# Sampled-softmax loss kernel: index clamping into padded tables, gather semaphores, bias and weight staging, mask split, PE fill work and a softplus tail

A Trainium2 kernel in raw Bass, reviewed for correctness before it was run.

## The reference

~~~python
import numpy as np
import jax
import jax.numpy as jnp
def _softmax(x, axis=-1):
    return jax.nn.softmax(x, axis=axis)
def _gelu(x):
    return jax.nn.gelu(x, approximate=True)
def _silu(x):
    return jax.nn.silu(x)
def _sigmoid(x):
    return jax.nn.sigmoid(x)
def _layernorm(x, axis=-1, eps=1e-05):
    m = jnp.mean(x, axis=axis, keepdims=True)
    v = jnp.var(x, axis=axis, keepdims=True)
    return (x - m) / jnp.sqrt(v + eps)
def _scatter_add(tgt, idx, src, axis=0):
    return tgt.at[idx].add(src)
def _segment_sum(src, seg, n):
    return jax.ops.segment_sum(src, seg, n)
kernel_name = 'mk_rec_standalone_d1_rec_r8_748985'
def setup_inputs(seed: int=0):
    np.random.seed(seed)
    _w = jnp.asarray
    def _rec_inputs():
        import jax
        import jax.numpy as jnp
        _rk = jax.random.key(seed)
        r_movie_id = jax.random.randint(jax.random.fold_in(_rk, 1), (2048, 1), 145, 999883, jnp.int32)
        r_target_movie_id = jax.random.randint(jax.random.fold_in(_rk, 2), (2048, 1), 238, 999973, jnp.int32)
        return (r_movie_id, r_target_movie_id)
    r_movie_id, r_target_movie_id = _rec_inputs()
    def _L0_rec_setup():
        import jax, jax.numpy as jnp
        import numpy as np
        VOCAB = 125000
        EMBED = 64
        BATCH = 1024
        NUM_SAMPLED = 1024
        NEG_INF = -1000000000.0
        def _log_uniform_expected_count(ids, num_sampled, range_max):
            idsf = ids.astype(jnp.float32)
            p = (jnp.log(idsf + 2.0) - jnp.log(idsf + 1.0)) / jnp.log(float(range_max) + 1.0)
            return -jnp.expm1(num_sampled * jnp.log1p(-p))
        key = jax.random.key(seed)
        k1, k2, k3, k4, k5, k6 = jax.random.split(key, 6)
        movie_id = jax.random.randint(k1, (BATCH, 1), 0, VOCAB, dtype=jnp.int32)
        target_movie_id = jax.random.randint(k2, (BATCH, 1), 0, VOCAB, dtype=jnp.int32)
        sampled_ids = jax.random.randint(k3, (NUM_SAMPLED,), 0, VOCAB, dtype=jnp.int32)
        front_emb = jax.random.normal(k4, (VOCAB, EMBED), dtype=jnp.float32) * 0.05
        after_emb = jax.random.normal(k5, (VOCAB, EMBED), dtype=jnp.float32) * 0.05
        after_bias = jax.random.normal(k6, (VOCAB,), dtype=jnp.float32) * 0.05
        return {'movie_id': movie_id, 'target_movie_id': target_movie_id, 'sampled_ids': sampled_ids, 'front_emb': front_emb, 'after_emb': after_emb, 'after_bias': after_bias}
    _L0_rec_all = _L0_rec_setup()
    _L0_rec_in = {k: v for k, v in _L0_rec_all.items() if k in ('sampled_ids', 'front_emb', 'after_emb', 'after_bias')}
    del _L0_rec_all
    return {'r_movie_id': r_movie_id, 'r_target_movie_id': r_target_movie_id, 'L0_rec_sampled_ids': _L0_rec_in['sampled_ids'], 'L0_rec_front_emb': _L0_rec_in['front_emb'], 'L0_rec_after_emb': _L0_rec_in['after_emb'], 'L0_rec_after_bias': _L0_rec_in['after_bias']}
def reference(r_movie_id, r_target_movie_id, L0_rec_sampled_ids, L0_rec_front_emb, L0_rec_after_emb, L0_rec_after_bias):
    import jax
    import jax.numpy as jnp
    def _L0_rec_ref(movie_id, target_movie_id, sampled_ids, front_emb, after_emb, after_bias):
        import jax, jax.numpy as jnp
        import numpy as np
        VOCAB = 125000
        EMBED = 64
        BATCH = 1024
        NUM_SAMPLED = 1024
        NEG_INF = -1000000000.0
        def _log_uniform_expected_count(ids, num_sampled, range_max):
            idsf = ids.astype(jnp.float32)
            p = (jnp.log(idsf + 2.0) - jnp.log(idsf + 1.0)) / jnp.log(float(range_max) + 1.0)
            return -jnp.expm1(num_sampled * jnp.log1p(-p))
        inputs = front_emb[movie_id[:, 0]]
        labels = target_movie_id[:, 0]
        true_w = after_emb[labels]
        true_b = after_bias[labels]
        samp_w = after_emb[sampled_ids]
        samp_b = after_bias[sampled_ids]
        true_logits = jnp.sum(inputs * true_w, axis=-1) + true_b
        sampled_logits = jnp.einsum('bd,sd->bs', inputs, samp_w) + samp_b
        true_logits = true_logits - jnp.log(_log_uniform_expected_count(labels, NUM_SAMPLED, VOCAB))
        sampled_logits = sampled_logits - jnp.log(_log_uniform_expected_count(sampled_ids, NUM_SAMPLED, VOCAB))[None, :]
        hits = sampled_ids[None, :] == labels[:, None]
        sampled_logits = jnp.where(hits, sampled_logits + NEG_INF, sampled_logits)
        logits = jnp.concatenate([true_logits[:, None], sampled_logits], axis=1)
        loss = jax.nn.logsumexp(logits, axis=1) - logits[:, 0]
        return loss
    y = _L0_rec_ref(r_movie_id, r_target_movie_id, L0_rec_sampled_ids, L0_rec_front_emb, L0_rec_after_emb, L0_rec_after_bias)
    return y
_drawn_inputs = setup_inputs
def setup_inputs(seed=0):
    import zlib
    import numpy as np
    out = dict(_drawn_inputs(seed))
    spreads = {}
    factors = {'L0_rec_front_emb': 8.0, 'L0_rec_after_emb': 8.0, 'L0_rec_after_bias': 7.005}
    for name, (base, spread) in spreads.items():
        noise = np.random.default_rng([zlib.crc32(name.encode()), seed]).standard_normal(out[name].shape)
        drawn = base * np.exp(spread * noise) if base else spread * noise
        out[name] = jnp.asarray(drawn.astype(out[name].dtype))
    for name, factor in factors.items():
        out[name] = (out[name] * factor).astype(out[name].dtype)
    return out
~~~

## The kernel before

This version passed the check below.

~~~python
import math
import numpy as np
import concourse.bass as bass
from concourse import mybir
from concourse.alu_op_type import AluOpType as ALU
from contextlib import ExitStack
P = 128
VOCAB = 125000
EMBED = 64
AUG = EMBED + 1
SAMPLES = 1024
BATCH = 2048
SAMPLE_TILES = SAMPLES // P
TILES = BATCH // P
NEG_INF = -1e9
BANK = 512
SLOTS = 3
QUARTERS = 4
T_SEMS = 4
CORR = SAMPLE_TILES + TILES
X_GROUPS = [(0, 1), (1, 2)] + [(t, t + 2) for t in range(2, TILES, 2)]
ACT_MASKS = (0, 2, 4, 6, 8, 10, 12, 13, 15)
SQRT_HALF = 0.70710677
LOG_P = (0.070376836, -0.1151461, 0.116769984)
LOG_Q = (-0.12420141, 0.14249323, -0.16668057)
LOG_R = (0.20000714, -0.24999994, 0.3333333)
LN2_LOW, LN2_HIGH = -0.00021219444, 0.6933594
def log_uniform_loss(nc, ids, sample_row, front, after, front_last, after_last, out):
    f32, f32r, i32 = mybir.dt.float32, mybir.dt.float32r, mybir.dt.int32
    ACT = mybir.ActivationFunctionType
    ctx = ExitStack()
    with ctx:
        def sb(name, shape, dt=f32):
            return ctx.enter_context(nc.sbuf_tensor(name, shape, dt))
        def sem(name):
            return ctx.enter_context(nc.semaphore(name))
        LAB = SAMPLE_TILES
        MOV = SAMPLE_TILES + TILES
        COLS = MOV + TILES
        id_cols = sb("id_cols", [P, COLS], i32)
        wrap = sb("wrap", [P, COLS])
        wrapped = sb("wrapped", [P, COLS])
        rows = sb("rows", [P, COLS], i32)
        label = sb("label", [P, TILES])
        neg_label = sb("neg_label", [P, TILES])
        sample_ids = sb("sample_ids", [P, SAMPLES], i32)
        ident = sb("ident", [P, P])
        big = sb("big", [P, 1])
        ln_big = sb("ln_big", [P, 1])
        w_rows = sb("w_rows", [P, SAMPLE_TILES, AUG])
        x_rows = sb("x_rows", [P, TILES, AUG])
        t_rows = sb("t_rows", [P, TILES, AUG])
        wT_high = sb("wT_high", [P, SAMPLES], f32r)
        wT_low = sb("wT_low", [P, SAMPLES], f32r)
        xT = sb("xT", [P, BATCH], f32r)
        b_cols = sb("b_cols", [P, SAMPLE_TILES])
        b_split = sb("b_split", [P, SAMPLE_TILES, 2], f32r)
        b_parts = sb("b_parts", [P, SAMPLES], f32r)
        ones = sb("ones", [P, P], f32r)
        masks = sb("masks", [P, TILES, SAMPLES])
        prod = sb("prod", [P, TILES, AUG])
        arg = sb("arg", [P, 2 * CORR])
        expo_i = sb("expo_i", [P, 2 * CORR], i32)
        mant_i = sb("mant_i", [P, 2 * CORR], i32)
        small = sb("small", [P, 2 * CORR])
        expo = sb("expo", [P, 2 * CORR])
        mant_small = sb("mant_small", [P, 2 * CORR])
        r = sb("r", [P, 2 * CORR])
        r2 = sb("r2", [P, 2 * CORR])
        r3 = sb("r3", [P, 2 * CORR])
        poly = sb("poly", [P, 2 * CORR])
        poly_q = sb("poly_q", [P, 2 * CORR])
        poly_r = sb("poly_r", [P, 2 * CORR])
        half = sb("half", [P, 2 * CORR])
        logs = sb("logs", [P, 2 * CORR])
        diff = sb("diff", [P, CORR])
        tries = sb("tries", [P, CORR])
        series = sb("series", [P, CORR])
        exp_tries = sb("exp_tries", [P, CORR])
        is_small = sb("is_small", [P, CORR], i32)
        count = sb("count", [P, CORR])
        below = sb("below", [P, CORR])
        log_count = sb("log_count", [P, CORR])
        lowest = sb("lowest", [P, 2, TILES])
        sums = sb("sums", [P, TILES])
        dots = sb("dots", [P, TILES])
        floor = sb("floor", [P, TILES])
        shifted = sb("shifted", [P, 2, TILES])
        weights = sb("weights", [P, 2, TILES])
        total = sb("total", [P, TILES])
        log_total = sb("log_total", [P, TILES])
        loss = sb("loss", [P, TILES])
        psum = ctx.enter_context(nc.psum_tensor("psum", [P, 8, BANK], f32))
        def logits(t):
            return psum[:, 2 * (t % SLOTS):2 * (t % SLOTS) + 2, :].rearrange("p a n -> p (a n)")
        def x_bank(g):
            return 2 * SLOTS + g % 2
        def x_arrived(g):
            return sum(16 * (b - a) for a, b in X_GROUPS[g % 2:g + 1:2])
        def x_cols(g):
            a, b = X_GROUPS[g]
            return slice(a * P, b * P)
        def group_of(t):
            return t if t < 2 else t // 2 + 1
        def w_cols(q):
            return slice(2 * q * P, (2 * q + 2) * P)
        ids_in = sem("ids_in")
        row_in = sem("row_in")
        rows_ok = sem("rows_ok")
        last_in = sem("last_in")
        consts_ok = sem("consts_ok")
        ident_zero = sem("ident_zero")
        ident_ok = sem("ident_ok")
        labels_ok = sem("labels_ok")
        w_in = [sem(f"w_in{q}") for q in range(QUARTERS)]
        x_in = [sem(f"x_in{k}") for k in range(2)]
        t_in = [sem(f"t_in{k}") for k in range(T_SEMS)]
        step = sem("step")
        tries_ok = sem("tries_ok")
        exp_tries_ok = sem("exp_tries_ok")
        count_ok = sem("count_ok")
        log_count_ok = sem("log_count_ok")
        w_turned = sem("w_turned")
        wT_high_ok = sem("wT_high_ok")
        wT_low_ok = sem("wT_low_ok")
        b_split_ok = sem("b_split_ok")
        b_turned = sem("b_turned")
        b_parts_ok = sem("b_parts_ok")
        x_turned = sem("x_turned")
        x_high_ok = sem("x_high_ok")
        xT_ok = sem("xT_ok")
        logits_ok = sem("logits_ok")
        act_square = sem("act_square")
        act_mask = sem("act_mask")
        dve_mask = sem("dve_mask")
        lowest_ok = sem("lowest_ok")
        exp_ok = sem("exp_ok")
        dot_ok = sem("dot_ok")
        shifted_ok = sem("shifted_ok")
        weights_ok = sem("weights_ok")
        total_ok = sem("total_ok")
        log_ok = sem("log_ok")
        loss_ok = sem("loss_ok")
        out_ok = sem("out_ok")
        DVE_MASKS = [t for t in range(TILES) if t not in ACT_MASKS]
        block = ctx.enter_context(nc.Block())
        @block.sync
        def _(sp):
            sp.dma_start(id_cols[:, :], ids).then_inc(ids_in, 16)
            sp.dma_start(sample_ids[:, :], sample_row.rearrange("(a n) -> a n", a=1).to_broadcast([P, SAMPLES])
                         ).then_inc(row_in, 16)
            sp.dma_start(x_rows[:, :, :].rearrange("p t c -> p (t c)"),
                         front_last.rearrange("(a n) -> a n", a=1).to_broadcast([P, TILES * AUG])).then_inc(last_in, 16)
            sp.dma_start(t_rows[:, :, :].rearrange("p t c -> p (t c)"),
                         after_last.rearrange("(a n) -> a n", a=1).to_broadcast([P, TILES * AUG])).then_inc(last_in, 16)
            sp.wait_ge(loss_ok, 1)
            sp.dma_start(out.rearrange("(p t) -> p t", t=TILES), loss[:, :]).then_inc(out_ok, 16)
            sp.wait_ge(out_ok, 16)
        @block.gpsimd
        def _(pool):
            pool.memset(ident[:, :], 0.0).then_inc(ident_zero, 1)
            pool.memset(ones[:, :].bitcast(f32), 1.0).then_inc(consts_ok, 1)
            pool.memset(b_parts[:, :].bitcast(f32), 0.0).then_inc(consts_ok, 1)
            pool.wait_ge(ident_zero, 1)
            pool.affine_select(out=ident[:, :], in_=ident[:, :], compare_op=ALU.not_equal, fill=1.0,
                               base=0, pattern=[[-1, P]], channel_multiplier=1).then_inc(ident_ok, 1)
            def gather(dst, table, col):
                return pool.indirect_dma_start(dst, None, table,
                                               bass.IndirectOffsetOnAxis(ap=rows[:, col:col + 1], axis=0),
                                               bounds_check=VOCAB - 1, oob_is_err=False)
            pool.wait_ge(rows_ok, 1)
            for j in range(SAMPLE_TILES):
                gather(w_rows[:, j, :], after, j).then_inc(w_in[j // 2], 16)
            pool.wait_ge(last_in, 32)
            for g in range(len(X_GROUPS)):
                if g >= 2:
                    pool.wait_ge(x_in[g % 2], x_arrived(g - 2))
                for t in range(*X_GROUPS[g]):
                    gather(x_rows[:, t, 0:EMBED], front, MOV + t).then_inc(x_in[g % 2], 16)
            for t in range(TILES):
                if t >= T_SEMS:
                    pool.wait_ge(t_in[t % T_SEMS], 16 * (t // T_SEMS))
                gather(t_rows[:, t, :], after, LAB + t).then_inc(t_in[t % T_SEMS], 16)
        @block.tensor
        def _(pe):
            pe.wait_ge(ident_ok, 1)
            pe.wait_ge(consts_ok, 2)
            def turn_w(q):
                pe.wait_ge(w_in[q], 32)
                for i in range(2):
                    m = nc.tensor.transpose(psum[0:EMBED, q, i * P:(i + 1) * P], w_rows[:, 2 * q + i, 0:EMBED],
                                            ident[:, :])
                m.then_inc(w_turned, 1)
            def turn_b(h):
                for i in range(4):
                    m = nc.tensor.transpose(psum[0:2, 4 + h, i * P:(i + 1) * P],
                                            b_split[:, 4 * h + i, :].bitcast(f32), ident[:, :])
                m.then_inc(b_turned, 1)
            def turn_x(g):
                pe.wait_ge(x_in[g % 2], x_arrived(g))
                if g >= 2:
                    pe.wait_ge(xT_ok, g - 1)
                for i, t in enumerate(range(*X_GROUPS[g])):
                    m = nc.tensor.transpose(psum[0:EMBED, x_bank(g), i * P:(i + 1) * P], x_rows[:, t, 0:EMBED],
                                            ident[:, :])
                m.then_inc(x_turned, 1)
            def keep_busy(n):
                for _ in range(n):
                    nc.tensor.matmul(psum[:, 7, :], ones[:, :], ones[:, 0:1].to_broadcast([P, BANK]),
                                     start=True, stop=True)
            for q in range(QUARTERS):
                turn_w(q)
                keep_busy((2, 4, 4, 0)[q])
            pe.wait_ge(b_split_ok, 1)
            turn_b(0)
            turn_b(1)
            keep_busy(1)
            turn_x(0)
            turn_x(1)
            def score(t):
                if t >= SLOTS:
                    pe.wait_ge(exp_ok, t - SLOTS + 1)
                x = xT[:, t * P:(t + 1) * P]
                for h in range(2):
                    part = slice(h * BANK, (h + 1) * BANK)
                    o = psum[:, 2 * (t % SLOTS) + h, :]
                    nc.tensor.matmul(o, x, wT_high[:, part], start=True, stop=False)
                    nc.tensor.matmul(o, x, wT_low[:, part], start=False, stop=False)
                    m = nc.tensor.matmul(o, ones[:, :], b_parts[:, part], start=False, stop=True)
                m.then_inc(logits_ok, 1)
            pe.wait_ge(wT_low_ok, QUARTERS)
            pe.wait_ge(b_parts_ok, 2)
            for t in range(TILES):
                if t % 2 == 0 and 2 <= t < TILES - 2:
                    turn_x(group_of(t + 2))
                pe.wait_ge(xT_ok, group_of(t) + 1)
                score(t)
                if t == 0:
                    turn_x(group_of(2))
        @block.scalar
        def _(act):
            nc.scalar.preload_act_table_set("natural_log_exp_and_others")
            def square(t):
                nc.scalar.activation(masks[:, t, :], sample_ids[:, :], ACT.Square,
                                     bias=neg_label[:, t:t + 1], scale=1.0).then_inc(act_square, 1)
            def hit(t):
                act.wait_ge(act_square, ACT_MASKS.index(t) + 1)
                nc.scalar.activation(masks[:, t, :], masks[:, t, :], ACT.Exp, bias=ln_big[:, 0:1],
                                     scale=-256.0).then_inc(act_mask, 1)
            def raise_w(q):
                act.wait_ge(w_turned, q + 1)
                nc.scalar.copy(wT_high[0:EMBED, w_cols(q)], psum[0:EMBED, q, 0:2 * P])
                nc.scalar.copy(wT_high[EMBED:, w_cols(q)], psum[0:EMBED, q, 0:2 * P]).then_inc(wT_high_ok, 1)
            def copy_b(h):
                act.wait_ge(b_turned, h + 1)
                nc.scalar.copy(b_parts[0:2, h * BANK:(h + 1) * BANK], psum[0:2, 4 + h, :]).then_inc(b_parts_ok, 1)
            def raise_x(g):
                act.wait_ge(x_turned, g + 1)
                n = x_cols(g).stop - x_cols(g).start
                nc.scalar.mul(xT[0:EMBED, x_cols(g)], psum[0:EMBED, x_bank(g), 0:n], -1.0).then_inc(x_high_ok, 1)
            def exps(t):
                act.wait_ge(lowest_ok, t + 1)
                nc.scalar.activation(logits(t), logits(t), ACT.Exp, bias=lowest[:, 0, t:t + 1], scale=-1.0,
                                     accum_out=sums[:, t:t + 1]).then_inc(exp_ok, 1)
            act.wait_ge(consts_ok, 2)
            act.wait_ge(row_in, 16)
            act.wait_ge(labels_ok, 1)
            square(0)
            hit(0)
            square(2)
            raise_w(0)
            hit(2)
            act.wait_ge(tries_ok, 1)
            nc.scalar.activation(exp_tries[:, :], tries[:, :], ACT.Exp, scale=-1.0).then_inc(exp_tries_ok, 1)
            raise_w(1)
            square(4)
            raise_w(2)
            act.wait_ge(count_ok, 1)
            nc.scalar.activation(log_count[:, :], count[:, :], ACT.Ln).then_inc(log_count_ok, 1)
            hit(4)
            raise_w(3)
            copy_b(0)
            copy_b(1)
            raise_x(0)
            raise_x(1)
            square(6)
            hit(6)
            raise_x(2)
            square(8)
            between = {0: (hit, 8), 1: (hit, 10), 2: (square, 12), 3: (square, 13), 4: (hit, 13),
                       5: (square, 15), 6: (hit, 15)}
            behind = {0: (square, 10), 2: (hit, 12)}
            for u in range(TILES // 2):
                exps(2 * u)
                if 2 * u + 4 < TILES:
                    raise_x(group_of(2 * u + 4))
                if u in between:
                    make, t = between[u]
                    make(t)
                exps(2 * u + 1)
                if u in behind:
                    make, t = behind[u]
                    make(t)
            act.wait_ge(shifted_ok, 1)
            nc.scalar.activation(weights[:, :, :], shifted[:, :, :], ACT.Exp).then_inc(weights_ok, 1)
            act.wait_ge(total_ok, 1)
            nc.scalar.activation(log_total[:, :], total[:, :], ACT.Ln).then_inc(log_ok, 1)
        @block.vector
        def _(dve):
            V = nc.vector
            linked = [0]
            def link(ins):
                linked[0] += 1
                ins.then_inc(step, 1)
                dve.wait_ge(step, linked[0])
            def make_mask(t):
                V.scalar_tensor_tensor(masks[:, t, :], sample_ids[:, :], label[:, t:t + 1],
                                       big[:, 0:1].to_broadcast([P, SAMPLES]), ALU.is_equal,
                                       ALU.mult).then_inc(dve_mask, 1)
            def lower_w(q):
                dve.wait_ge(wT_high_ok, q + 1)
                for half_rows in (slice(0, EMBED), slice(EMBED, P)):
                    m = V.tensor_tensor(wT_low[half_rows, w_cols(q)], psum[0:EMBED, q, 0:2 * P],
                                        wT_high[0:EMBED, w_cols(q)].bitcast(f32), ALU.subtract)
                m.then_inc(wT_low_ok, 1)
            def lower_x(g):
                dve.wait_ge(x_high_ok, g + 1)
                n = x_cols(g).stop - x_cols(g).start
                V.scalar_tensor_tensor(xT[EMBED:, x_cols(g)], psum[0:EMBED, x_bank(g), 0:n], -1.0,
                                       xT[0:EMBED, x_cols(g)].bitcast(f32), ALU.mult, ALU.subtract).then_inc(xT_ok, 1)
            dve.wait_ge(ids_in, 16)
            V.tensor_scalar(wrap[:, :], id_cols[:, :], 0.0, float(VOCAB), ALU.is_lt, ALU.mult)
            V.tensor_scalar(wrapped[:, LAB:], id_cols[:, LAB:], float(-VOCAB), None, ALU.max)
            link(V.tensor_scalar(wrapped[:, 0:LAB], id_cols[:, 0:LAB], float(-VOCAB), float(VOCAB - 1),
                                 ALU.max, ALU.min))
            V.tensor_tensor(rows[:, :], wrapped[:, :], wrap[:, :], ALU.add).then_inc(rows_ok, 1)
            V.memset(big[:, :], -NEG_INF)
            V.memset(ln_big[:, :], math.log(-NEG_INF))
            V.tensor_scalar(label[:, :], id_cols[:, LAB:MOV], 1.0, None, ALU.mult)
            V.tensor_scalar(neg_label[:, :], id_cols[:, LAB:MOV], -1.0, None, ALU.mult).then_inc(labels_ok, 1)
            V.tensor_scalar(below[:, :], id_cols[:, 0:CORR], 0.0, 3e38, ALU.min, ALU.mult)
            V.tensor_scalar(arg[:, 0:CORR], id_cols[:, 0:CORR], 1.0, None, ALU.add)
            link(V.tensor_scalar(arg[:, CORR:], id_cols[:, 0:CORR], 2.0, None, ALU.add))
            bits = arg[:, :].bitcast(i32)
            V.tensor_scalar(expo_i[:, :], bits, 23, None, ALU.logical_shift_right)
            link(V.tensor_scalar(mant_i[:, :], bits, 0x7fffff, 0x3f000000, ALU.bitwise_and, ALU.bitwise_or))
            m = mant_i[:, :].bitcast(f32)
            V.tensor_scalar(small[:, :], m, SQRT_HALF, None, ALU.is_lt)
            link(V.scalar_tensor_tensor(mant_small[:, :], m, SQRT_HALF, m, ALU.is_lt, ALU.mult))
            V.scalar_tensor_tensor(expo[:, :], expo_i[:, :], 126.0, small[:, :], ALU.subtract, ALU.subtract)
            link(V.scalar_tensor_tensor(r[:, :], m, 1.0, mant_small[:, :], ALU.subtract, ALU.add))
            V.tensor_scalar(poly[:, :], r[:, :], LOG_P[0], LOG_P[1], ALU.mult, ALU.add)
            V.tensor_scalar(poly_q[:, :], r[:, :], LOG_Q[0], LOG_Q[1], ALU.mult, ALU.add)
            V.tensor_scalar(poly_r[:, :], r[:, :], LOG_R[0], LOG_R[1], ALU.mult, ALU.add)
            link(V.tensor_tensor(r2[:, :], r[:, :], r[:, :], ALU.mult))
            V.tensor_tensor(poly[:, :], poly[:, :], r[:, :], ALU.mult)
            V.tensor_tensor(poly_q[:, :], poly_q[:, :], r[:, :], ALU.mult)
            V.tensor_tensor(poly_r[:, :], poly_r[:, :], r[:, :], ALU.mult)
            V.scalar_tensor_tensor(half[:, :], r2[:, :], -0.5, r[:, :], ALU.mult, ALU.add)
            link(V.tensor_tensor(r3[:, :], r2[:, :], r[:, :], ALU.mult))
            link(V.scalar_tensor_tensor(poly[:, :], poly[:, :], LOG_P[2], r3[:, :], ALU.add, ALU.mult))
            link(V.scalar_tensor_tensor(poly[:, :], poly_q[:, :], LOG_Q[2], poly[:, :], ALU.add, ALU.add))
            link(V.tensor_tensor(poly[:, :], poly[:, :], r3[:, :], ALU.mult))
            link(V.scalar_tensor_tensor(poly[:, :], poly_r[:, :], LOG_R[2], poly[:, :], ALU.add, ALU.add))
            link(V.tensor_tensor(poly[:, :], poly[:, :], r3[:, :], ALU.mult))
            link(V.scalar_tensor_tensor(poly[:, :], expo[:, :], LN2_LOW, poly[:, :], ALU.mult, ALU.add))
            link(V.tensor_tensor(half[:, :], half[:, :], poly[:, :], ALU.add))
            link(V.scalar_tensor_tensor(logs[:, :], expo[:, :], LN2_HIGH, half[:, :], ALU.mult, ALU.add))
            link(V.tensor_tensor(diff[:, :], logs[:, CORR:], logs[:, 0:CORR], ALU.subtract))
            log_range = math.log(VOCAB + 1.0)
            c = [SAMPLES / (n * log_range ** n) for n in range(1, 6)]
            link(V.tensor_scalar(tries[:, :], diff[:, :], c[4], c[3], ALU.mult, ALU.add))
            link(V.tensor_tensor(tries[:, :], tries[:, :], diff[:, :], ALU.mult))
            for n in (2, 1, 0):
                link(V.scalar_tensor_tensor(tries[:, :], tries[:, :], c[n], diff[:, :], ALU.add, ALU.mult))
            e = [(-1.0) ** n / math.factorial(n + 1) for n in range(7)]
            V.tensor_scalar(is_small[:, :], tries[:, :], 0.5, None, ALU.is_lt).then_inc(tries_ok, 1)
            link(V.tensor_scalar(series[:, :], tries[:, :], e[6], e[5], ALU.mult, ALU.add))
            link(V.tensor_tensor(series[:, :], series[:, :], tries[:, :], ALU.mult))
            for n in (4, 3, 2, 1, 0):
                link(V.scalar_tensor_tensor(series[:, :], series[:, :], e[n], tries[:, :], ALU.add, ALU.mult))
            dve.wait_ge(exp_tries_ok, 1)
            link(V.tensor_scalar(count[:, :], exp_tries[:, :], -1.0, 1.0, ALU.mult, ALU.add))
            link(V.copy_predicated(count[:, :], is_small[:, :], series[:, :]))
            V.tensor_tensor(count[:, :], count[:, :], below[:, :], ALU.add).then_inc(count_ok, 1)
            lower_w(0)
            lower_w(1)
            lower_w(2)
            for q in range(QUARTERS):
                dve.wait_ge(w_in[q], 32)
            dve.wait_ge(log_count_ok, 1)
            link(V.tensor_tensor(b_cols[:, :], log_count[:, 0:SAMPLE_TILES], w_rows[:, :, EMBED], ALU.subtract))
            link(V.tensor_copy(b_split[:, :, 0], b_cols[:, :]))
            V.tensor_tensor(b_split[:, :, 1], b_cols[:, :], b_split[:, :, 0].bitcast(f32),
                            ALU.subtract).then_inc(b_split_ok, 1)
            dve.wait_ge(row_in, 16)
            make_mask(DVE_MASKS[0])
            lower_w(3)
            lower_x(0)
            lower_x(1)
            make_mask(DVE_MASKS[1])
            def mask_and_reduce(t):
                dve.wait_ge(logits_ok, t + 1)
                if t in ACT_MASKS:
                    dve.wait_ge(act_mask, ACT_MASKS.index(t) + 1)
                else:
                    dve.wait_ge(dve_mask, DVE_MASKS.index(t) + 1)
                V.tensor_tensor_reduce(out=logits(t), in0=logits(t), in1=masks[:, t, :],
                                       scale=1.0, scalar=3e38, op0=ALU.add, op1=ALU.min,
                                       accum_out=lowest[:, 0, t:t + 1]).then_inc(lowest_ok, 1)
            def dot(t):
                g = group_of(t)
                dve.wait_ge(x_in[g % 2], x_arrived(g))
                dve.wait_ge(t_in[t % T_SEMS], 16 * (t // T_SEMS + 1))
                V.tensor_tensor_reduce(out=prod[:, t, :], in0=x_rows[:, t, :], in1=t_rows[:, t, :],
                                       scale=1.0, scalar=0.0, op0=ALU.mult, op1=ALU.add,
                                       accum_out=dots[:, t:t + 1]).then_inc(dot_ok, 1)
            dots_behind = {8: 1, 9: 2, 10: 2, 11: 2, 12: 2, 13: 2, 14: 4, 15: 1}
            dots_done = 0
            dve.wait_ge(consts_ok, 2)
            for t in range(TILES):
                mask_and_reduce(t)
                if t == 0:
                    lower_x(group_of(2))
                if t % 2 and t + 3 < TILES:
                    lower_x(group_of(t + 3))
                if t % 2 == 0 and t // 2 + 2 < len(DVE_MASKS):
                    make_mask(DVE_MASKS[t // 2 + 2])
                for _ in range(dots_behind.get(t, 0)):
                    dot(dots_done)
                    dots_done += 1
            dve.wait_ge(dot_ok, TILES)
            link(V.tensor_tensor(lowest[:, 1, :], log_count[:, SAMPLE_TILES:], dots[:, :], ALU.subtract))
            link(V.tensor_tensor(floor[:, :], lowest[:, 0, :], lowest[:, 1, :], ALU.min))
            V.tensor_tensor(shifted[:, 0, :], floor[:, :], lowest[:, 0, :], ALU.subtract)
            V.tensor_tensor(shifted[:, 1, :], floor[:, :], lowest[:, 1, :], ALU.subtract).then_inc(shifted_ok, 1)
            dve.wait_ge(weights_ok, 1)
            dve.wait_ge(exp_ok, TILES)
            link(V.tensor_tensor(total[:, :], sums[:, :], weights[:, 0, :], ALU.mult))
            V.tensor_tensor(total[:, :], total[:, :], weights[:, 1, :], ALU.add).then_inc(total_ok, 1)
            dve.wait_ge(log_ok, 1)
            V.tensor_tensor(loss[:, :], log_total[:, :], shifted[:, 1, :], ALU.subtract).then_inc(loss_ok, 1)
def kernel(**inputs):
    import concourse.bacc as bacc
    from concourse.bass_utils import run_bass_kernel_spmd as run
    nc = bacc.Bacc("TRN2", target_bir_lowering=False, num_devices=1)
    got = {k: np.asarray(v) for k, v in inputs.items()}
    sampled = got["L0_rec_sampled_ids"]
    arrays = {
        "ids": np.concatenate([sampled.reshape(SAMPLE_TILES, P).T, got["r_target_movie_id"].reshape(P, TILES),
                               got["r_movie_id"].reshape(P, TILES)], axis=1),
        "sample_row": sampled,
        "front": got["L0_rec_front_emb"],
        "after": np.concatenate([got["L0_rec_after_emb"], got["L0_rec_after_bias"].reshape(VOCAB, 1)], axis=1),
    }
    last = np.concatenate([arrays["front"][-1], np.ones(1, np.float32)])
    arrays["front_last"] = np.concatenate([last] * TILES)
    arrays["after_last"] = np.concatenate([arrays["after"][-1]] * TILES)
    arrays = {k: np.ascontiguousarray(a) for k, a in arrays.items()}
    args = [nc.dram_tensor(k, a.shape, mybir.dt.from_np(a.dtype), kind="ExternalInput").ap()
            for k, a in arrays.items()]
    out = nc.dram_tensor("out", (BATCH,), mybir.dt.float32, kind="ExternalOutput").ap()
    log_uniform_loss(nc, *args, out)
    return run(nc, [arrays], core_ids=[0]).results[0]["out"]
~~~

## The change

The change removes work and waits around the sampled-softmax loss. Out-of-range ids are clamped to distinct rows of tables padded with copies of the last row, so gathers need no pre-filled destinations, and each gather group gets its own semaphore. Bias splitting is pipelined by weight quarter, mask building is rebalanced between the Scalar and Vector engines, and extra matmuls keep the PE busy after each score. The true-logit dots are batched, and the final combination becomes a softplus of the gap between the sampled logsumexp and the true logit.

~~~diff
--- before.py
+++ after.py
@@ -15,18 +15,19 @@
 NEG_INF = -1e9
 BANK = 512
 SLOTS = 3
 QUARTERS = 4
-T_SEMS = 4
 CORR = SAMPLE_TILES + TILES
+SPREAD = P * (CORR + TILES)
 X_GROUPS = [(0, 1), (1, 2)] + [(t, t + 2) for t in range(2, TILES, 2)]
-ACT_MASKS = (0, 2, 4, 6, 8, 10, 12, 13, 15)
+ACT_MASKS = (0, 1, 2, 3, 6, 9, 12, 15)
+T_GROUPS = [(0, 4), (4, 8), (8, 12), (12, 13), (13, 14), (14, 15), (15, 16)]
 SQRT_HALF = 0.70710677
 LOG_P = (0.070376836, -0.1151461, 0.116769984)
 LOG_Q = (-0.12420141, 0.14249323, -0.16668057)
 LOG_R = (0.20000714, -0.24999994, 0.3333333)
 LN2_LOW, LN2_HIGH = -0.00021219444, 0.6933594
-def log_uniform_loss(nc, ids, sample_row, front, after, front_last, after_last, out):
+def log_uniform_loss(nc, ids, sample_row, front, after, out):
     f32, f32r, i32 = mybir.dt.float32, mybir.dt.float32r, mybir.dt.int32
     ACT = mybir.ActivationFunctionType
     ctx = ExitStack()
     with ctx:
@@ -37,16 +38,16 @@
         LAB = SAMPLE_TILES
         MOV = SAMPLE_TILES + TILES
         COLS = MOV + TILES
         id_cols = sb("id_cols", [P, COLS], i32)
+        limits = sb("limits", [P, COLS], i32)
         wrap = sb("wrap", [P, COLS])
         wrapped = sb("wrapped", [P, COLS])
         rows = sb("rows", [P, COLS], i32)
         label = sb("label", [P, TILES])
         neg_label = sb("neg_label", [P, TILES])
         sample_ids = sb("sample_ids", [P, SAMPLES], i32)
         ident = sb("ident", [P, P])
-        big = sb("big", [P, 1])
         ln_big = sb("ln_big", [P, 1])
         w_rows = sb("w_rows", [P, SAMPLE_TILES, AUG])
         x_rows = sb("x_rows", [P, TILES, AUG])
         t_rows = sb("t_rows", [P, TILES, AUG])
@@ -80,24 +81,26 @@
         is_small = sb("is_small", [P, CORR], i32)
         count = sb("count", [P, CORR])
         below = sb("below", [P, CORR])
         log_count = sb("log_count", [P, CORR])
-        lowest = sb("lowest", [P, 2, TILES])
+        lowest = sb("lowest", [P, TILES])
         sums = sb("sums", [P, TILES])
+        log_sums = sb("log_sums", [P, TILES])
+        base = sb("base", [P, TILES])
         dots = sb("dots", [P, TILES])
-        floor = sb("floor", [P, TILES])
-        shifted = sb("shifted", [P, 2, TILES])
-        weights = sb("weights", [P, 2, TILES])
-        total = sb("total", [P, TILES])
-        log_total = sb("log_total", [P, TILES])
+        gap = sb("gap", [P, TILES])
+        neg_gap = sb("neg_gap", [P, TILES])
+        ratio = sb("ratio", [P, TILES])
+        rest = sb("rest", [P, TILES])
         loss = sb("loss", [P, TILES])
         psum = ctx.enter_context(nc.psum_tensor("psum", [P, 8, BANK], f32))
         def logits(t):
             return psum[:, 2 * (t % SLOTS):2 * (t % SLOTS) + 2, :].rearrange("p a n -> p (a n)")
         def x_bank(g):
             return 2 * SLOTS + g % 2
         def x_arrived(g):
-            return sum(16 * (b - a) for a, b in X_GROUPS[g % 2:g + 1:2])
+            a, b = X_GROUPS[g]
+            return 16 * (b - a)
         def x_cols(g):
             a, b = X_GROUPS[g]
             return slice(a * P, b * P)
         def group_of(t):
@@ -105,17 +108,18 @@
         def w_cols(q):
             return slice(2 * q * P, (2 * q + 2) * P)
         ids_in = sem("ids_in")
         row_in = sem("row_in")
+        limits_ok = sem("limits_ok")
         rows_ok = sem("rows_ok")
-        last_in = sem("last_in")
-        consts_ok = sem("consts_ok")
+        pool_consts_ok = sem("pool_consts_ok")
+        dve_consts_ok = sem("dve_consts_ok")
         ident_zero = sem("ident_zero")
         ident_ok = sem("ident_ok")
         labels_ok = sem("labels_ok")
         w_in = [sem(f"w_in{q}") for q in range(QUARTERS)]
-        x_in = [sem(f"x_in{k}") for k in range(2)]
-        t_in = [sem(f"t_in{k}") for k in range(T_SEMS)]
+        x_in = [sem(f"x_in{g}") for g in range(len(X_GROUPS))]
+        t_in = [sem(f"t_in{k}") for k in range(len(T_GROUPS))]
         step = sem("step")
         tries_ok = sem("tries_ok")
         exp_tries_ok = sem("exp_tries_ok")
         count_ok = sem("count_ok")
@@ -124,9 +128,10 @@
         wT_high_ok = sem("wT_high_ok")
         wT_low_ok = sem("wT_low_ok")
         b_split_ok = sem("b_split_ok")
         b_turned = sem("b_turned")
-        b_parts_ok = sem("b_parts_ok")
+        b_low_ok = sem("b_low_ok")
+        b_high_ok = sem("b_high_ok")
         x_turned = sem("x_turned")
         x_high_ok = sem("x_high_ok")
         xT_ok = sem("xT_ok")
         logits_ok = sem("logits_ok")
@@ -134,13 +139,14 @@
         act_mask = sem("act_mask")
         dve_mask = sem("dve_mask")
         lowest_ok = sem("lowest_ok")
         exp_ok = sem("exp_ok")
+        log_sums_ok = sem("log_sums_ok")
+        prod_ok = sem("prod_ok")
         dot_ok = sem("dot_ok")
-        shifted_ok = sem("shifted_ok")
-        weights_ok = sem("weights_ok")
-        total_ok = sem("total_ok")
-        log_ok = sem("log_ok")
+        neg_gap_ok = sem("neg_gap_ok")
+        ratio_ok = sem("ratio_ok")
+        rest_ok = sem("rest_ok")
         loss_ok = sem("loss_ok")
         out_ok = sem("out_ok")
         DVE_MASKS = [t for t in range(TILES) if t not in ACT_MASKS]
         block = ctx.enter_context(nc.Block())
@@ -148,57 +154,50 @@
         def _(sp):
             sp.dma_start(id_cols[:, :], ids).then_inc(ids_in, 16)
             sp.dma_start(sample_ids[:, :], sample_row.rearrange("(a n) -> a n", a=1).to_broadcast([P, SAMPLES])
                          ).then_inc(row_in, 16)
-            sp.dma_start(x_rows[:, :, :].rearrange("p t c -> p (t c)"),
-                         front_last.rearrange("(a n) -> a n", a=1).to_broadcast([P, TILES * AUG])).then_inc(last_in, 16)
-            sp.dma_start(t_rows[:, :, :].rearrange("p t c -> p (t c)"),
-                         after_last.rearrange("(a n) -> a n", a=1).to_broadcast([P, TILES * AUG])).then_inc(last_in, 16)
             sp.wait_ge(loss_ok, 1)
             sp.dma_start(out.rearrange("(p t) -> p t", t=TILES), loss[:, :]).then_inc(out_ok, 16)
             sp.wait_ge(out_ok, 16)
         @block.gpsimd
         def _(pool):
+            pool.iota(limits[:, :], pattern=[[P, COLS]], base=VOCAB - 1, channel_multiplier=1).then_inc(limits_ok, 1)
             pool.memset(ident[:, :], 0.0).then_inc(ident_zero, 1)
-            pool.memset(ones[:, :].bitcast(f32), 1.0).then_inc(consts_ok, 1)
-            pool.memset(b_parts[:, :].bitcast(f32), 0.0).then_inc(consts_ok, 1)
+            pool.memset(x_rows[:, :, EMBED], 1.0).then_inc(pool_consts_ok, 1)
             pool.wait_ge(ident_zero, 1)
             pool.affine_select(out=ident[:, :], in_=ident[:, :], compare_op=ALU.not_equal, fill=1.0,
                                base=0, pattern=[[-1, P]], channel_multiplier=1).then_inc(ident_ok, 1)
             def gather(dst, table, col):
                 return pool.indirect_dma_start(dst, None, table,
-                                               bass.IndirectOffsetOnAxis(ap=rows[:, col:col + 1], axis=0),
-                                               bounds_check=VOCAB - 1, oob_is_err=False)
+                                               bass.IndirectOffsetOnAxis(ap=rows[:, col:col + 1], axis=0))
             pool.wait_ge(rows_ok, 1)
             for j in range(SAMPLE_TILES):
                 gather(w_rows[:, j, :], after, j).then_inc(w_in[j // 2], 16)
-            pool.wait_ge(last_in, 32)
             for g in range(len(X_GROUPS)):
-                if g >= 2:
-                    pool.wait_ge(x_in[g % 2], x_arrived(g - 2))
                 for t in range(*X_GROUPS[g]):
-                    gather(x_rows[:, t, 0:EMBED], front, MOV + t).then_inc(x_in[g % 2], 16)
-            for t in range(TILES):
-                if t >= T_SEMS:
-                    pool.wait_ge(t_in[t % T_SEMS], 16 * (t // T_SEMS))
-                gather(t_rows[:, t, :], after, LAB + t).then_inc(t_in[t % T_SEMS], 16)
+                    gather(x_rows[:, t, 0:EMBED], front, MOV + t).then_inc(x_in[g], 16)
+            for k, (a, b) in enumerate(T_GROUPS):
+                for t in range(a, b):
+                    gather(t_rows[:, t, :], after, LAB + t).then_inc(t_in[k], 16)
         @block.tensor
         def _(pe):
             pe.wait_ge(ident_ok, 1)
-            pe.wait_ge(consts_ok, 2)
+            pe.wait_ge(dve_consts_ok, 1)
             def turn_w(q):
                 pe.wait_ge(w_in[q], 32)
                 for i in range(2):
                     m = nc.tensor.transpose(psum[0:EMBED, q, i * P:(i + 1) * P], w_rows[:, 2 * q + i, 0:EMBED],
                                             ident[:, :])
                 m.then_inc(w_turned, 1)
-            def turn_b(h):
-                for i in range(4):
-                    m = nc.tensor.transpose(psum[0:2, 4 + h, i * P:(i + 1) * P],
-                                            b_split[:, 4 * h + i, :].bitcast(f32), ident[:, :])
+            def turn_b(q):
+                pe.wait_ge(b_split_ok, q + 1)
+                for i in range(2):
+                    j = 2 * (q % 2) + i
+                    m = nc.tensor.transpose(psum[0:2, 4 + q // 2, j * P:(j + 1) * P],
+                                            b_split[:, 2 * q + i, :].bitcast(f32), ident[:, :])
                 m.then_inc(b_turned, 1)
             def turn_x(g):
-                pe.wait_ge(x_in[g % 2], x_arrived(g))
+                pe.wait_ge(x_in[g], x_arrived(g))
                 if g >= 2:
                     pe.wait_ge(xT_ok, g - 1)
                 for i, t in enumerate(range(*X_GROUPS[g])):
                     m = nc.tensor.transpose(psum[0:EMBED, x_bank(g), i * P:(i + 1) * P], x_rows[:, t, 0:EMBED],
@@ -207,36 +206,45 @@
             def keep_busy(n):
                 for _ in range(n):
                     nc.tensor.matmul(psum[:, 7, :], ones[:, :], ones[:, 0:1].to_broadcast([P, BANK]),
                                      start=True, stop=True)
-            for q in range(QUARTERS):
-                turn_w(q)
-                keep_busy((2, 4, 4, 0)[q])
-            pe.wait_ge(b_split_ok, 1)
-            turn_b(0)
-            turn_b(1)
-            keep_busy(1)
-            turn_x(0)
-            turn_x(1)
             def score(t):
                 if t >= SLOTS:
                     pe.wait_ge(exp_ok, t - SLOTS + 1)
                 x = xT[:, t * P:(t + 1) * P]
                 for h in range(2):
+                    if t == 0:
+                        pe.wait_ge(wT_high_ok, 4 * h + 4)
+                        pe.wait_ge(wT_low_ok, 2 * h + 2)
+                        pe.wait_ge((b_low_ok, b_high_ok)[h], 1)
                     part = slice(h * BANK, (h + 1) * BANK)
                     o = psum[:, 2 * (t % SLOTS) + h, :]
                     nc.tensor.matmul(o, x, wT_high[:, part], start=True, stop=False)
                     nc.tensor.matmul(o, x, wT_low[:, part], start=False, stop=False)
                     m = nc.tensor.matmul(o, ones[:, :], b_parts[:, part], start=False, stop=True)
                 m.then_inc(logits_ok, 1)
-            pe.wait_ge(wT_low_ok, QUARTERS)
-            pe.wait_ge(b_parts_ok, 2)
+                for _ in range(3):
+                    nc.tensor.matmul(psum[:, x_bank(group_of(t)), :], ones[:, :],
+                                     ones[:, 0:1].to_broadcast([P, BANK]), start=True, stop=True)
+            turn_w(0)
+            keep_busy(2)
+            turn_w(1)
+            keep_busy(4)
+            turn_w(2)
+            turn_b(0)
+            turn_b(1)
+            keep_busy(3)
+            turn_w(3)
+            turn_b(2)
+            turn_b(3)
+            turn_x(0)
             for t in range(TILES):
                 if t % 2 == 0 and 2 <= t < TILES - 2:
                     turn_x(group_of(t + 2))
                 pe.wait_ge(xT_ok, group_of(t) + 1)
                 score(t)
                 if t == 0:
+                    turn_x(1)
                     turn_x(group_of(2))
         @block.scalar
         def _(act):
             nc.scalar.preload_act_table_set("natural_log_exp_and_others")
@@ -248,64 +256,58 @@
                 nc.scalar.activation(masks[:, t, :], masks[:, t, :], ACT.Exp, bias=ln_big[:, 0:1],
                                      scale=-256.0).then_inc(act_mask, 1)
             def raise_w(q):
                 act.wait_ge(w_turned, q + 1)
-                nc.scalar.copy(wT_high[0:EMBED, w_cols(q)], psum[0:EMBED, q, 0:2 * P])
-                nc.scalar.copy(wT_high[EMBED:, w_cols(q)], psum[0:EMBED, q, 0:2 * P]).then_inc(wT_high_ok, 1)
-            def copy_b(h):
-                act.wait_ge(b_turned, h + 1)
-                nc.scalar.copy(b_parts[0:2, h * BANK:(h + 1) * BANK], psum[0:2, 4 + h, :]).then_inc(b_parts_ok, 1)
+                nc.scalar.copy(wT_high[0:EMBED, w_cols(q)], psum[0:EMBED, q, 0:2 * P]).then_inc(wT_high_ok, 1)
+                act.wait_ge(wT_high_ok, 2 * q + 1)
+                nc.scalar.copy(wT_high[EMBED:, w_cols(q)], wT_high[0:EMBED, w_cols(q)].bitcast(f32)
+                               ).then_inc(wT_high_ok, 1)
             def raise_x(g):
                 act.wait_ge(x_turned, g + 1)
                 n = x_cols(g).stop - x_cols(g).start
                 nc.scalar.mul(xT[0:EMBED, x_cols(g)], psum[0:EMBED, x_bank(g), 0:n], -1.0).then_inc(x_high_ok, 1)
             def exps(t):
                 act.wait_ge(lowest_ok, t + 1)
-                nc.scalar.activation(logits(t), logits(t), ACT.Exp, bias=lowest[:, 0, t:t + 1], scale=-1.0,
+                nc.scalar.activation(logits(t), logits(t), ACT.Exp, bias=lowest[:, t:t + 1], scale=-1.0,
                                      accum_out=sums[:, t:t + 1]).then_inc(exp_ok, 1)
-            act.wait_ge(consts_ok, 2)
             act.wait_ge(row_in, 16)
             act.wait_ge(labels_ok, 1)
             square(0)
             hit(0)
-            square(2)
+            square(1)
             raise_w(0)
-            hit(2)
+            hit(1)
             act.wait_ge(tries_ok, 1)
             nc.scalar.activation(exp_tries[:, :], tries[:, :], ACT.Exp, scale=-1.0).then_inc(exp_tries_ok, 1)
             raise_w(1)
-            square(4)
-            raise_w(2)
             act.wait_ge(count_ok, 1)
             nc.scalar.activation(log_count[:, :], count[:, :], ACT.Ln).then_inc(log_count_ok, 1)
-            hit(4)
+            square(2)
+            raise_w(2)
+            act.wait_ge(b_turned, 2)
+            nc.scalar.copy(b_parts[0:2, 0:BANK], psum[0:2, 4, :]).then_inc(b_low_ok, 1)
+            hit(2)
             raise_w(3)
-            copy_b(0)
-            copy_b(1)
             raise_x(0)
             raise_x(1)
-            square(6)
-            hit(6)
             raise_x(2)
-            square(8)
-            between = {0: (hit, 8), 1: (hit, 10), 2: (square, 12), 3: (square, 13), 4: (hit, 13),
-                       5: (square, 15), 6: (hit, 15)}
-            behind = {0: (square, 10), 2: (hit, 12)}
-            for u in range(TILES // 2):
-                exps(2 * u)
-                if 2 * u + 4 < TILES:
-                    raise_x(group_of(2 * u + 4))
-                if u in between:
-                    make, t = between[u]
-                    make(t)
-                exps(2 * u + 1)
-                if u in behind:
-                    make, t = behind[u]
-                    make(t)
-            act.wait_ge(shifted_ok, 1)
-            nc.scalar.activation(weights[:, :, :], shifted[:, :, :], ACT.Exp).then_inc(weights_ok, 1)
-            act.wait_ge(total_ok, 1)
-            nc.scalar.activation(log_total[:, :], total[:, :], ACT.Ln).then_inc(log_ok, 1)
+            square(3)
+            hit(3)
+            between = {0: (square, 6), 1: (hit, 6), 3: (square, 9), 4: (hit, 9), 6: (square, 12), 7: (hit, 12),
+                       9: (square, 15), 10: (hit, 15)}
+            for t in range(TILES):
+                exps(t)
+                if t % 2 == 0 and t + 4 < TILES:
+                    raise_x(group_of(t + 4))
+                if t in between:
+                    make, u = between[t]
+                    make(u)
+            act.wait_ge(exp_ok, TILES)
+            nc.scalar.activation(log_sums[:, :], sums[:, :], ACT.Ln).then_inc(log_sums_ok, 1)
+            act.wait_ge(neg_gap_ok, 1)
+            nc.scalar.activation(ratio[:, :], neg_gap[:, :], ACT.Exp).then_inc(ratio_ok, 1)
+            act.wait_ge(ratio_ok, 1)
+            nc.scalar.activation(rest[:, :], ratio[:, :], ACT.Ln, bias=1.0).then_inc(rest_ok, 1)
         @block.vector
         def _(dve):
             V = nc.vector
             linked = [0]
@@ -313,30 +315,36 @@
                 linked[0] += 1
                 ins.then_inc(step, 1)
                 dve.wait_ge(step, linked[0])
             def make_mask(t):
-                V.scalar_tensor_tensor(masks[:, t, :], sample_ids[:, :], label[:, t:t + 1],
-                                       big[:, 0:1].to_broadcast([P, SAMPLES]), ALU.is_equal,
-                                       ALU.mult).then_inc(dve_mask, 1)
+                V.tensor_scalar(masks[:, t, :], sample_ids[:, :], label[:, t:t + 1], -NEG_INF, ALU.is_equal,
+                                ALU.mult).then_inc(dve_mask, 1)
             def lower_w(q):
-                dve.wait_ge(wT_high_ok, q + 1)
+                dve.wait_ge(wT_high_ok, 2 * q + 1)
                 for half_rows in (slice(0, EMBED), slice(EMBED, P)):
                     m = V.tensor_tensor(wT_low[half_rows, w_cols(q)], psum[0:EMBED, q, 0:2 * P],
                                         wT_high[0:EMBED, w_cols(q)].bitcast(f32), ALU.subtract)
                 m.then_inc(wT_low_ok, 1)
+            def split_b(q):
+                dve.wait_ge(w_in[q], 32)
+                pair = slice(2 * q, 2 * q + 2)
+                link(V.tensor_tensor(b_cols[:, pair], log_count[:, pair], w_rows[:, pair, EMBED], ALU.subtract))
+                link(V.tensor_copy(b_split[:, pair, 0], b_cols[:, pair]))
+                V.tensor_tensor(b_split[:, pair, 1], b_cols[:, pair], b_split[:, pair, 0].bitcast(f32),
+                                ALU.subtract).then_inc(b_split_ok, 1)
             def lower_x(g):
                 dve.wait_ge(x_high_ok, g + 1)
                 n = x_cols(g).stop - x_cols(g).start
                 V.scalar_tensor_tensor(xT[EMBED:, x_cols(g)], psum[0:EMBED, x_bank(g), 0:n], -1.0,
                                        xT[0:EMBED, x_cols(g)].bitcast(f32), ALU.mult, ALU.subtract).then_inc(xT_ok, 1)
+            V.memset(b_parts[:, :].bitcast(f32), 0.0)
+            V.memset(ones[:, :].bitcast(f32), 1.0).then_inc(dve_consts_ok, 1)
+            V.memset(ln_big[:, :], math.log(-NEG_INF))
+            dve.wait_ge(limits_ok, 1)
             dve.wait_ge(ids_in, 16)
             V.tensor_scalar(wrap[:, :], id_cols[:, :], 0.0, float(VOCAB), ALU.is_lt, ALU.mult)
-            V.tensor_scalar(wrapped[:, LAB:], id_cols[:, LAB:], float(-VOCAB), None, ALU.max)
-            link(V.tensor_scalar(wrapped[:, 0:LAB], id_cols[:, 0:LAB], float(-VOCAB), float(VOCAB - 1),
-                                 ALU.max, ALU.min))
+            link(V.scalar_tensor_tensor(wrapped[:, :], id_cols[:, :], float(-VOCAB), limits[:, :], ALU.max, ALU.min))
             V.tensor_tensor(rows[:, :], wrapped[:, :], wrap[:, :], ALU.add).then_inc(rows_ok, 1)
-            V.memset(big[:, :], -NEG_INF)
-            V.memset(ln_big[:, :], math.log(-NEG_INF))
             V.tensor_scalar(label[:, :], id_cols[:, LAB:MOV], 1.0, None, ALU.mult)
             V.tensor_scalar(neg_label[:, :], id_cols[:, LAB:MOV], -1.0, None, ALU.mult).then_inc(labels_ok, 1)
             V.tensor_scalar(below[:, :], id_cols[:, 0:CORR], 0.0, 3e38, ALU.min, ALU.mult)
             V.tensor_scalar(arg[:, 0:CORR], id_cols[:, 0:CORR], 1.0, None, ALU.add)
@@ -384,63 +392,68 @@
             link(V.copy_predicated(count[:, :], is_small[:, :], series[:, :]))
             V.tensor_tensor(count[:, :], count[:, :], below[:, :], ALU.add).then_inc(count_ok, 1)
             lower_w(0)
             lower_w(1)
-            lower_w(2)
-            for q in range(QUARTERS):
-                dve.wait_ge(w_in[q], 32)
             dve.wait_ge(log_count_ok, 1)
-            link(V.tensor_tensor(b_cols[:, :], log_count[:, 0:SAMPLE_TILES], w_rows[:, :, EMBED], ALU.subtract))
-            link(V.tensor_copy(b_split[:, :, 0], b_cols[:, :]))
-            V.tensor_tensor(b_split[:, :, 1], b_cols[:, :], b_split[:, :, 0].bitcast(f32),
-                            ALU.subtract).then_inc(b_split_ok, 1)
+            split_b(0)
+            split_b(1)
             dve.wait_ge(row_in, 16)
             make_mask(DVE_MASKS[0])
+            lower_w(2)
+            split_b(2)
+            make_mask(DVE_MASKS[1])
+            split_b(3)
+            dve.wait_ge(b_turned, QUARTERS)
+            V.tensor_copy(b_parts[0:2, BANK:], psum[0:2, 5, :]).then_inc(b_high_ok, 1)
             lower_w(3)
             lower_x(0)
             lower_x(1)
-            make_mask(DVE_MASKS[1])
             def mask_and_reduce(t):
                 dve.wait_ge(logits_ok, t + 1)
                 if t in ACT_MASKS:
                     dve.wait_ge(act_mask, ACT_MASKS.index(t) + 1)
                 else:
                     dve.wait_ge(dve_mask, DVE_MASKS.index(t) + 1)
                 V.tensor_tensor_reduce(out=logits(t), in0=logits(t), in1=masks[:, t, :],
                                        scale=1.0, scalar=3e38, op0=ALU.add, op1=ALU.min,
-                                       accum_out=lowest[:, 0, t:t + 1]).then_inc(lowest_ok, 1)
-            def dot(t):
-                g = group_of(t)
-                dve.wait_ge(x_in[g % 2], x_arrived(g))
-                dve.wait_ge(t_in[t % T_SEMS], 16 * (t // T_SEMS + 1))
-                V.tensor_tensor_reduce(out=prod[:, t, :], in0=x_rows[:, t, :], in1=t_rows[:, t, :],
-                                       scale=1.0, scalar=0.0, op0=ALU.mult, op1=ALU.add,
-                                       accum_out=dots[:, t:t + 1]).then_inc(dot_ok, 1)
-            dots_behind = {8: 1, 9: 2, 10: 2, 11: 2, 12: 2, 13: 2, 14: 4, 15: 1}
-            dots_done = 0
-            dve.wait_ge(consts_ok, 2)
+                                       accum_out=lowest[:, t:t + 1]).then_inc(lowest_ok, 1)
+            def dot(k):
+                a, b = T_GROUPS[k]
+                for g in range(group_of(a), group_of(b - 1) + 1):
+                    dve.wait_ge(x_in[g], x_arrived(g))
+                dve.wait_ge(t_in[k], 16 * (b - a))
+                if b - a == 1:
+                    V.tensor_tensor_reduce(out=prod[:, a, :], in0=x_rows[:, a, :], in1=t_rows[:, a, :],
+                                           scale=1.0, scalar=0.0, op0=ALU.mult, op1=ALU.add,
+                                           accum_out=dots[:, a:b]).then_inc(dot_ok, 1)
+                    return
+                V.tensor_tensor(prod[:, a:b, :], x_rows[:, a:b, :], t_rows[:, a:b, :], ALU.mult).then_inc(prod_ok, 1)
+                dve.wait_ge(prod_ok, k + 1)
+                V.tensor_reduce(dots[:, a:b], prod[:, a:b, :], mybir.AxisListType.X, ALU.add).then_inc(dot_ok, 1)
+            masks_made = 2
+            dve.wait_ge(pool_consts_ok, 1)
             for t in range(TILES):
                 mask_and_reduce(t)
                 if t == 0:
                     lower_x(group_of(2))
                 if t % 2 and t + 3 < TILES:
                     lower_x(group_of(t + 3))
-                if t % 2 == 0 and t // 2 + 2 < len(DVE_MASKS):
-                    make_mask(DVE_MASKS[t // 2 + 2])
-                for _ in range(dots_behind.get(t, 0)):
-                    dot(dots_done)
-                    dots_done += 1
-            dve.wait_ge(dot_ok, TILES)
-            link(V.tensor_tensor(lowest[:, 1, :], log_count[:, SAMPLE_TILES:], dots[:, :], ALU.subtract))
-            link(V.tensor_tensor(floor[:, :], lowest[:, 0, :], lowest[:, 1, :], ALU.min))
-            V.tensor_tensor(shifted[:, 0, :], floor[:, :], lowest[:, 0, :], ALU.subtract)
-            V.tensor_tensor(shifted[:, 1, :], floor[:, :], lowest[:, 1, :], ALU.subtract).then_inc(shifted_ok, 1)
-            dve.wait_ge(weights_ok, 1)
-            dve.wait_ge(exp_ok, TILES)
-            link(V.tensor_tensor(total[:, :], sums[:, :], weights[:, 0, :], ALU.mult))
-            V.tensor_tensor(total[:, :], total[:, :], weights[:, 1, :], ALU.add).then_inc(total_ok, 1)
-            dve.wait_ge(log_ok, 1)
-            V.tensor_tensor(loss[:, :], log_total[:, :], shifted[:, 1, :], ALU.subtract).then_inc(loss_ok, 1)
+                if masks_made < len(DVE_MASKS) and t % 3 != 2:
+                    make_mask(DVE_MASKS[masks_made])
+                    masks_made += 1
+                if t in (10, 12, 14):
+                    dot((t - 10) // 2)
+            dve.wait_ge(log_sums_ok, 1)
+            link(V.tensor_tensor(base[:, :], log_sums[:, :], lowest[:, :], ALU.subtract))
+            link(V.tensor_tensor(base[:, :], base[:, :], log_count[:, SAMPLE_TILES:], ALU.add))
+            for k in range(3, len(T_GROUPS)):
+                dot(k)
+            dve.wait_ge(dot_ok, len(T_GROUPS))
+            link(V.tensor_tensor(gap[:, :], base[:, :], dots[:, :], ALU.subtract))
+            V.scalar_tensor_tensor(neg_gap[:, :], gap[:, :], -1.0, gap[:, :], ALU.mult, ALU.min
+                                   ).then_inc(neg_gap_ok, 1)
+            dve.wait_ge(rest_ok, 1)
+            V.scalar_tensor_tensor(loss[:, :], gap[:, :], 0.0, rest[:, :], ALU.max, ALU.add).then_inc(loss_ok, 1)
 def kernel(**inputs):
     import concourse.bacc as bacc
     from concourse.bass_utils import run_bass_kernel_spmd as run
     nc = bacc.Bacc("TRN2", target_bir_lowering=False, num_devices=1)
@@ -452,11 +465,10 @@
         "sample_row": sampled,
         "front": got["L0_rec_front_emb"],
         "after": np.concatenate([got["L0_rec_after_emb"], got["L0_rec_after_bias"].reshape(VOCAB, 1)], axis=1),
     }
-    last = np.concatenate([arrays["front"][-1], np.ones(1, np.float32)])
-    arrays["front_last"] = np.concatenate([last] * TILES)
-    arrays["after_last"] = np.concatenate([arrays["after"][-1]] * TILES)
+    for k in ("front", "after"):
+        arrays[k] = np.concatenate([arrays[k], np.repeat(arrays[k][-1:], SPREAD, axis=0)])
     arrays = {k: np.ascontiguousarray(a) for k, a in arrays.items()}
     args = [nc.dram_tensor(k, a.shape, mybir.dt.from_np(a.dtype), kind="ExternalInput").ap()
             for k, a in arrays.items()]
     out = nc.dram_tensor("out", (BATCH,), mybir.dt.float32, kind="ExternalOutput").ap()
~~~

## The check

The check is the build for the chip, then a run in the instruction-level simulator with its race detector on. The run must end, and the outputs must be finite and agree with the reference within bounds. The ways it can end:

A. it passes
B. a data race: two accesses to the same memory (SBUF, PSUM or DRAM) that nothing orders, a PSUM bank conflict among them
C. a semaphore race: a wait that different increments can meet, or an increment or clear that is not ordered with a wait and can change what the wait sees
D. deadlock or hang: instructions wait on each other for ever, whether the build finds the cycle, the simulator stops, or the run times out
E. NaN or inf turns up in an output or on the way
F. wrong values: finite, but they differ from the reference by more than the check allows
G. a read of memory that was never written or still holds another tile's data, or an access out of bounds
H. the build refuses the kernel: no space, an operand or instruction that the hardware rules do not allow, or a check of the builder such as low-precision accumulation
I. the chip stops the program with an error

## The review, before the run

**PE fill matmuls on the x banks (riskiest).** `score(t)` now ends with three matmuls into `psum[:, x_bank(group_of(t)), :]`, banks that ACT and DVE also read.
- Before `score(t)`, PE waits `xT_ok >= group_of(t) + 1`. `lower_x(g)` gives that increment after waiting on `x_high_ok`, so both readers of group g are finished.
- The next user of the bank is group g+2. At even t from 2 to 12 the preceding `turn_x` is for g+1, which lies in the other bank.
- At t=0, `turn_x(1)` (bank 7) and `turn_x(2)` (bank 6) both follow the fill in bank 6 in PE order. At t=1 the fill is in bank 7, and `turn_x(3)` comes at t=2.
- Groups 0 to 8 alternate cleanly to the end.

**Banks 0–5 at start-up.**
- `raise_w` reads PSUM once. Its second copy reads SBUF after `wT_high_ok >= 2q+1`, the same count `lower_w` needs before reading bank q, so ACT and DVE never share the bank.
- `score(0)` waits for 4 and 8 on `wT_high_ok` and 2 and 4 on `wT_low_ok`, which frees banks 0–3 before `score(0)` and `score(1)` write them.
- Bias transposes use bank 4 (ACT reads after `b_turned >= 2`) and bank 5 (DVE reads after 4). `score(0)` waits for both copies, and `score(2)` reuses the banks later.

**`b_parts` and `ones`.** Both are DVE memsets, with only the second signalling. In-order completion covers the first, as the old code already relied on for `ln_big`. ACT's write into `b_parts` follows through PE's `dve_consts_ok` wait and `b_turned`.

**Deadlock.**
- DVE does `split_b(0)` and `split_b(1)` before `lower_w(2)`. ACT does `raise_w(2)` before waiting `b_turned >= 2`. PE has done `turn_w(2)` by then.
- `split_b(2)` and `split_b(3)` precede DVE's wait for `b_turned` 4, and PE needs only `w_in[3]` in between.
- `raise_x(1)` needs `turn_x(1)` after `score(0)`, which needs only `lower_x(0)` and the weights.
- In the steady loop, `raise_x(3)` follows `exps(0)` and `turn_x(3)` follows `score(1)`. There is no cycle.

**Masks.** `DVE_MASKS` is 4,5,7,8,10,11,13,14. Two are built early and the rest at t=0,1,3,4,6,7, all before use. ACT builds 6, 9, 12 and 15 after `exps` 1, 4, 7 and 10, also early enough. Square and hit counts match `ACT_MASKS.index`.

**Gathers.**
- `limits` runs from 124999 to 124999+127+128·39 = 130118. The tables have 130120 rows. Ids between `VOCAB` and the limit also land on copies of the last row. All values are exact in fp32.
- Each group's wait equals the sum of its increments (16, 32 or 64), so no partial completion satisfies it.
- Forty gathers of 128 rows have no throttling; this looks modest for the descriptor rings.

**`x_rows`.** Pool's memset writes only column 64, and gathers write columns 0:64. The memset is not explicitly waited on before the gathers, but the bytes are disjoint. DVE waits `pool_consts_ok` before reading column 64. A detector using bounding ranges could object.

**Dots and tail.**
- Batched dots wait for groups 0–2, 3–4 and 5–6. `prod_ok` reaches k+1 and `dot_ok` reaches 7.
- PSUM holds negated logits, so `base` = log_sums − lowest + log_count, and `gap` is the sampled logsumexp minus the true logit.
- The loss is max(gap,0)+ln(1+exp(−|gap|)), the reference formula. `sums` is at least about 1, so the log is finite.
- Same-engine reads of `sums`, `ratio`, `base` and `gap` have waits.

**Builder.** The new call forms include `iota`, positional `tensor_reduce`, an immediate `bias=1.0`, and a gather without bounds. They look legal, but no earlier line confirms them. SBUF use and about 58 semaphores fit.

**Least trust:** the unordered memset/gather pair on `x_rows`, then the new builder calls.

A 85%, B 5%, C 1%, D 1%, E 1%, F 2%, G 1%, H 4%, I 0%.

Forecast: A.

## The result

The version passed the check. It also gave the right result on a Trainium2 chip.

## Why

No run with a part left out is shown. The passes, in the simulator with its race detector and on the chip, decide the outcome; the reasons below are read from the code. Each slip described is not run.

**Fill matmuls in the x banks.** After `score(t)`, three matmuls overwrite `x_bank(group_of(t))`. PE reaches them only past `pe.wait_ge(xT_ok, group_of(t) + 1)`. `lower_x(g)` gives that count after waiting on `x_high_ok`, so ACT and DVE have both finished with group g's bank.

The transposes already waiting for their readers are in the other bank. At t=2 the fill goes to bank 6 (group 2), while group 3 was just turned into bank 7. Filling `x_bank(group_of(t) + 1)` instead could, from t=1 on, overwrite transposes not yet read, or meet a reader in the same bank. The Trainium skill's "PSUM — Partial Sum Buffer" page calls that a collision, with mostly wrong reads.

**Weights and biases at start-up.** `wT_high_ok` now rises twice per quarter. `lower_w` waits for `2 * q + 1`, after ACT's only PSUM read of bank q. ACT's second copy reads SBUF.

Half h of `score(0)` needs quarters 2h and 2h+1, hence waits of 4 and 8 on `wT_high_ok` and 2 and 4 on `wT_low_ok`. Keeping the old `q + 1` in `lower_w` would let DVE run before the copy of a later quarter: q=1 would pass at 2, which quarter 0 alone supplies.

Bank 4 is read by ACT after `b_turned` reaches 2, and bank 5 by DVE after 4. `score(0)` waits on `b_low_ok` and `b_high_ok`, so `score(2)` finds both banks free.

**Order of the bias chain.** On DVE, `split_b(3)` stands before `dve.wait_ge(b_turned, QUARTERS)`. PE's `turn_b(3)` needs `b_split_ok` at 4, which `split_b(3)` supplies. With the wait moved above `split_b(3)`, DVE would wait for PE while PE waited for DVE's later instruction.

**Gathers without bounds checks.** The largest limit is 124999 + 128·39 + 127 = 130118. The tables hold 125000 + 5120 = 130120 rows, and every row past the vocabulary copies the last one. Clamping therefore keeps the reference's values without pre-filled destinations. Without the padding, out-of-range ids could have given row indices past the table.

Each gather group has its own semaphore and waits for its full sum: 16 or 32 for x, 64 or 16 for t. The Trainium skill's "DMA: Bandwidth & Descriptors" page warns that a partial count on a shared semaphore does not say which transfer landed.

**`x_rows`.** Pool's memset writes column 64 and the gathers write columns 0:64. The bytes are disjoint, and the check passed, race detector on, with no explicit wait between them. DVE waits on `pool_consts_ok` before the dots read column 64.

**Tail.** PSUM holds negated logits, so `log_sums - lowest` is the sampled logsumexp. `gap` subtracts the true logit, `dots - log_count`. `neg_gap` is −|gap|, so the exponential stays at or below 1, and the loss is max(gap, 0) + ln(1 + exp(−|gap|)). Using exp(gap) directly would risk overflow at a large gap. Waits on `exp_ok`, `ratio_ok`, `prod_ok`, `dot_ok` and `step` order the same-engine reads of `sums`, `ratio`, `prod`, `dots`, `base` and `gap`.

**Not settled.** The evidence does not show how much margin the descriptor rings have with forty unthrottled gathers, nor how close the numbers lie to the bounds. Whether the shown inputs exercise negative ids is answered by their ranges: they do not.

## On a chip

A simulator pass leaves open how real timing treats the unthrottled gathers. The right result on the Trainium2 chip shows that this did not spoil the case that was run; nothing shown says how many runs or which other inputs were tried.

## The review in hindsight

The forecast was right. The deciding step was following the fill matmuls group by group: "`lower_x(g)` gives that increment after waiting on `x_high_ok`, so both readers of group g are finished", together with the observation that the next transposes lie in the other bank. The row count, a largest index of 130118 against 130120 rows, closed the second large risk.

The place named for least trust, the memset and gathers on `x_rows`, was harmless: the columns are disjoint and the detector accepted them. The builder calls it doubted were accepted too.

One step was loose. The review says `score(0)` "needs only `lower_x(0)` and the weights", but it also waits on `b_low_ok` and `b_high_ok`, as the review's own bullet on banks 4 and 5 says. That does not alter the verdict: ACT's copy for the low half precedes `raise_x(0)` and DVE's copy for the high half precedes `lower_x(0)`, so neither is behind `turn_x(1)`. The remark that forty gathers look "modest for the descriptor rings" was an impression without a count.

## What to carry to other kernels

When filler work is added to a shared PSUM bank, list the bank's readers and next writer for each loop parity, and find the wait that ends the last read. When a semaphore starts to rise more often per trip, recompute every wait on it. When a bounds check is replaced by clamping, compare the largest index with the padded row count. When gathers share a semaphore and their issuer does not wait on it between them, check that each wait equals the sum of every increment that can have been issued on it by then.
